# A change to a kernel

A Trainium2 kernel in raw Bass for eight cores. Each change is traced through the code before it is run; then its result is given, and at the end why.

## The inputs

The reference program's inputs, by name, type and shape, before any split over the cores:

~~~text
x: float32 [16, 56, 56, 384]
L0_conv_w_h: float32 [384, 384]
L0_conv_b_h: float32 [384]
L0_conv_w_c: float32 [384, 384]
L0_conv_b_c: float32 [384]
L0_conv_w_r1: float32 [384, 96]
L0_conv_b_r1: float32 [96]
L0_conv_w_r2: float32 [96, 1152]
L0_conv_b_r2: float32 [1152]
L0_conv_w_p: float32 [384, 384]
L0_conv_b_p: float32 [384]
~~~

## The kernel

This version passes the check below. Parts that the changes do not touch are left out, as marked.

~~~python
import numpy as np
import concourse.bass as bass
from concourse import mybir
from contextlib import ExitStack
WINDOW_W, WINDOW_C = 5, 20
LOW, HIGH = WINDOW_C // 2, WINDOW_C - WINDOW_C // 2 - 1
SHIFT_PERIOD = 8
SHIFTS = (-2, -1, 0, 1, 2, 1, 0, -1)
MOVED = tuple(r for r in range(SHIFT_PERIOD) if SHIFTS[r])
STILL = tuple(r for r in range(SHIFT_PERIOD) if not SHIFTS[r])
GROUPS = 32
EPS = 1e-5
TINY = 2.0 ** -63
P = 128
CORES = 8
ERF_TOP = (-2.72614225801306e-10, 2.77068142495902e-08, -2.10102402082508e-06, -5.69250639462346e-05,
           -7.34990630326855e-04, -2.95459980854025e-03, -1.60960333262415e-02)
ERF_LOW = (0.0, 0.0, -1.45660718464996e-05, -2.13374055278905e-04, -1.68282697438203e-03,
           -7.37332916720468e-03, -1.42647390514189e-02)
def geometry(shape):
    B, H, W, C = shape
    g = dict(B=B, H=H, W=W, C=C, KT=C // P, NPX=H * W, ROWS=8)
    g["PITCH"] = W + 2
    g["CHUNKS"] = H // g["ROWS"]
    g["CPX"] = g["ROWS"] * W
    return g
def edge_rows(C):
    KT, rows, at = C // P, [], 0
    for k in range(KT - 1):
        rows.append((k, P - LOW, LOW, at))
        at += LOW
    for k in range(1, KT):
        rows.append((k, 0, HIGH, at))
        at += HIGH
    return rows, at
def channel_slabs(C):
    KT, each = C // P, P // SHIFT_PERIOD
    def block(t, r):
        return [t * P + q * SHIFT_PERIOD + r for q in range(each)]
    last = [block(KT - 1, r) for r in MOVED]
    more = SHIFT_PERIOD - len(MOVED)
    slabs = [sum([block(t, r) for r in MOVED] + last[more * t:more * (t + 1)], []) for t in range(KT - 1)]
    rest = sum(last[more * (KT - 1):], [])
    return slabs, rest, [c for c in range(C) if c % SHIFT_PERIOD in STILL]
def constant_blob(g):
    C, KT, W, H = g["C"], g["KT"], g["W"], g["H"]
    blobs, at = ([], []), {}
    def put(name, a, blob=0):
        full = np.zeros((P, a.shape[1]), np.float32)
        full[:a.shape[0]] = a
        n = sum(b.shape[1] for b in blobs[blob])
        blobs[blob].append(full)
        at[name] = (n, n + a.shape[1])
    put("ident", np.eye(P))
    c = np.arange(C)
    per = C // GROUPS
    same = (c[:, None] // per == c[None, :] // per).astype(np.float64)
    for k in range(KT):
        for m in range(KT):
            if abs(k - m) <= 1:
                put(f"group{k}{m}", same[k * P:(k + 1) * P, m * P:(m + 1) * P], 1)
    slabs, rest, _ = channel_slabs(C)
    for m, members in enumerate(slabs + [3 * rest]):
        for k in range(KT):
            near = same[k * P:(k + 1) * P][:, members]
            if near.any():
                put(f"slab{k}{m}", np.pad(near, ((0, 0), (0, P - len(members)))), 1)
    box = ((c[:, None] >= c[None, :] - LOW) & (c[:, None] <= c[None, :] + HIGH)).astype(np.float64)
    put("band32", box[0:P, 0:P])
    rows, _ = edge_rows(C)
    for m in range(KT):
        edge = np.zeros((P, P))
        for k, first, count, row in rows:
            if abs(k - m) == 1:
                part = box[k * P + first:k * P + first + count, m * P:(m + 1) * P]
                edge[row:row + count] = part
                edge[P // 2 + row:P // 2 + row + count] = part
        put(f"edge{m}", edge, 1)
    w = np.r_[0:WINDOW_W // 2, W - WINDOW_W // 2:W]
    taps = np.minimum(w + WINDOW_W // 2, W - 1) - np.maximum(w - WINDOW_W // 2, 0) + 1
    put("taps", np.repeat(taps[None, :] / WINDOW_W, P, 0))
    s = np.array(SHIFTS)[np.arange(P) % SHIFT_PERIOD]
    lost = np.stack([s <= -1, s <= -2, s >= 2, s >= 1], 1).astype(np.float64)
    put("lost", lost / (H * W))
    put("lost_share", (lost.sum(1) / H)[:, None])
    put("erf", np.repeat(np.stack([ERF_TOP, ERF_LOW], 1).reshape(1, -1), P, 0))
    consts, ones = (np.concatenate(b, 1) for b in blobs)
    ones = np.ascontiguousarray(ones).view(np.uint16)[:, 1::2]
    return [np.ascontiguousarray(consts), np.ascontiguousarray(ones).view(np.float32)], at
class Steps:
    def __init__(self, eng, sem, per_image, image):
        self.eng, self.sem, self.per, self.base, self.k = eng, sem, per_image, per_image * image, 0
    def __call__(self, ins):
        self.k += 1
        ins.then_inc(self.sem, 1)
    def settle(self):
        self.eng.wait_ge(self.sem, self.base + self.k)
    def then(self, ins):
        self(ins)
        self.settle()
    def end(self):
        assert self.k == self.per, (self.k, self.per)
def build(nc, g, at, xT, whT, whsT, wcT, w_p, w_r1, w_r2, b_h, b_c, b_p, b_r1, b_r2, blob, ones, outT):
    f32, f16, bf16 = mybir.dt.float32, mybir.dt.float16, mybir.dt.bfloat16
    ALU, ACT, AX = mybir.AluOpType, mybir.ActivationFunctionType, mybir.AxisListType
    B, H, W, C, KT, NPX = (g[k] for k in ("B", "H", "W", "C", "KT", "NPX"))
    ROWS, CHUNKS, CPX, PITCH = (g[k] for k in ("ROWS", "CHUNKS", "CPX", "PITCH"))
    assert B == 2
    CQ = w_r1.shape[1]
    BANK = 512
    HALO = 2 * W
    SLAB = ROWS * PITCH
    LEAD = WINDOW_W
    WS = 64.0
    GM = KT * CHUNKS
    NF = 2 * KT
    SLOT = (0, 1, 2, 0, 1, 2, 1)
    SLOTS = 3
    USES = [SLOT.count(s) for s in range(SLOTS)]
    slabs, rest, still = channel_slabs(C)
    FULL, REST = len(slabs), len(rest)
    REST_K = 3 * REST
    NH = FULL * P + REST_K
    EACH = P // SHIFT_PERIOD
    STILL_AT, STILL_STEP = STILL[0], STILL[1] - STILL[0]
    XG0, XG1, XH, XA = 14, 13, 14, 11
    READS = (6, 5, 4, 0, 1, 2, 3)
    STAGED = (4, 5, 6)
    AHEAD = 2
    EDGES, EDGE_N = edge_rows(C)
    LOWROW = P // 2
    EDGE_K = LOWROW + EDGE_N
# ... lines 133 to 135 left out
    with ctx:
        def sb(name, shape, dt=f32):
            return ctx.enter_context(nc.sbuf_tensor(name, shape, dt))
        def sem(name):
            return ctx.enter_context(nc.semaphore(name))
# ... lines 141 to 164 left out
        spare_x = sb("spare_x", [P, KT, CPX])
        edge = sb("edge", [P, 2, 2, SLAB])
        ratios = [wh[:, :, 0:CPX],
                  wcc[:, :, :, :].rearrange("p s t c -> p (s t c)")[:, 0:KT * CPX].rearrange("p (t n) -> p t n", t=KT),
# ... lines 169 to 213 left out
        ps_m = [ctx.enter_context(nc.psum_tensor(f"ps_m{s}", [P, BANK], f32)) for s in range(2)]
        ps_num = [ctx.enter_context(nc.psum_tensor(f"ps_num{s}", [P, BANK], f32)) for s in range(KT)]
        ps_den = [ctx.enter_context(nc.psum_tensor(f"ps_den{s}", [P, BANK], f32)) for s in range(2)]
        ps_p = ctx.enter_context(nc.psum_tensor("ps_p", [P, BANK], f32))
# ... lines 218 to 220 left out
        S_N, E_N = 2 * KT * SLAB, 2 * SLAB
        XG_N = 2 * KT * (LEAD + SLAB)
        second = [spare[:, 4 * S_N + e * XG_N:4 * S_N + (e + 1) * XG_N].bitcast(f32).rearrange("p (t n) -> p t n", t=KT)
                  for e in range(2)]
        def rows_buffer(done):
            return second if done >= CHUNKS and (done - CHUNKS) % 2 == 0 else (xg, xq)
        def rows_last(done):
            if done == CHUNKS:
                return 0
            return done if done < CHUNKS else done - 1
        buffers = [(sums[:, b, :, :, :], edge[:, b, :, :]) for b in range(2)]
        for b in range(2):
            a, e = b * 2 * S_N, b * 2 * E_N
            buffers.append((spare[:, a:a + 2 * S_N].bitcast(f32).rearrange("p (q t n) -> p q t n", q=2, t=KT),
                            spare_edge[:, e:e + 2 * E_N].bitcast(f32).rearrange("p (q n) -> p q n", q=2)))
        def buffer(done):
            return buffers[done % 2 if done < CHUNKS else (2, 3, 1, 0)[(done - CHUNKS) % 4]]
        def last_use(done):
            return max((d for d in range(done) if buffer(d)[0] is buffer(done)[0]), default=None)
        def lent(t, start, n, parts=P):
            return x1T[0:parts, t, start:start + n]
        def by_tile(a):
            return a.rearrange("p (t n) -> p t n", t=KT)
# ... lines 244 to 246 left out
        def k(name, parts=P):
            a, b = at[name]
            return cst[0:parts, a:b]
        def k16(name):
            a, b = at[name]
            return one16[:, a:b]
# ... lines 253 to 259 left out
        def rows_of(a, lead):
            return a[:, lead:lead + SLAB].rearrange("p (r w) -> p r w", w=PITCH)[:, :, 0:W]
        def all_rows(t):
            return t[:, :, LEAD:LEAD + SLAB].rearrange("p t (r w) -> p t r w", w=PITCH)[:, :, :, 0:W]
        def high(a):
            return a.bitcast(bf16).rearrange("p (n h) -> p n h", h=2)[:, :, 1]
        def windows(a):
            return a.rearrange("p (r w) -> p r w", w=PITCH)[:, :, WINDOW_W // 2:WINDOW_W // 2 + W]
        def shifted(eng, slot, times):
            eng.wait_ge(s_sh[slot], 16 * len(MOVES) * times)
            eng.wait_ge(s_shr[slot], 16 * len(REST_MOVES) * times)
        def folded(c):
            return (REST_K if c == FULL else P), (KT + c if c < KT else c - KT)
        def staged(img, d):
            return img > 0 and d in STAGED
        def x_chunk(img, d, part):
            if staged(img, d):
                return stg[:, STAGED.index(d), :, part, :]
            return hl[:, :, part, HALO + d * CPX:HALO + (d + 1) * CPX]
        def x_loaded(img, c):
            return xin[:, c % 2, :, :] if img else first_x[c]
        def x1_all(img, c):
            if img and c < AHEAD:
                return xin[:, c, :, :]
            a = (c - AHEAD if img else c) * CPX
            return x1T[:, :, a:a + CPX]
        def x1_chunk(img, kt, c):
            return x1_all(img, c)[:, kt, :]
        def ratio(done):
            return ratios[done % len(ratios)]
# ... lines 290 to 329 left out
        s_hx = sem("means_ready")
        s_h = sem("hidden_product")
        s_gel = sem("gelu_ready")
        s_a = sem("logits")
        s_am = sem("logits_less_max")
        s_ae = sem("exponentials")
        s_g = sem("gates_ready")
        s_gh = sem("gated_high_written")
        s_gl = sem("gated_low_written")
        s_gc = sem("w_c_gated")
        s_gz = sem("still_channels_added")
        s_b = sem("bias_product")
        s_br = sem("bias_ready")
        s_f = sem("fold_product")
        s_fd = sem("fold_diagonal")
        s_fh = sem("fold_high")
        s_fl = sem("fold_low")
        s_mm = sem("projected")
        s_yb = sem("mean_taken_off")
        s_me = sem("x1_written")
        s_st1 = sem("x1_stats_written")
        s_stc = sem("staged_copied")
        s_xg = sem("xg_written")
        s_xp = sem("xg_written_by_pool")
        s_s = sem("sums_written")
        s_q = sem("squares_written")
        s_qw = sem("square_sums_written")
        s_tap = sem("cut_windows_scaled")
        s_sq = sem("sums_squared")
        s_e = [sem(f"edges_copied{b}") for b in range(2)]
        s_el = sem("edges_low_written")
        s_den = sem("den_ready")
        s_num = sem("num_ready")
        s_ln = sem("log_written")
        s_rec = sem("reciprocal_written")
        s_rat = sem("ratio_written")
        s_st = [sem(f"x1_stored{c}") for c in range(CHUNKS)]
        s_acc = [sem(f"ratio_added{b}") for b in range(len(ratios))]
        s_last = sem("last_ratio_added")
        def wait(eng, s, value):
            if value > 0:
                eng.wait_ge(s, value)
        ROUND_READ = ("read:0 read:1 read:2 read:3 read:4 read:5 read:6 moments0 lost norm0 hidden gate bias",)
        ROUND_FOLD = ("fold:0 fold:1 fold:2 fold:3 fold:4 fold:5",)
        ROUND_FIRST = (
            "project:0.0 keep:0.0 read:0 project:0.1 keep:0.1 project:0.2 keep:0.2 read:1",
            "project:1.0 keep:1.0 read:2 project:1.1 keep:1.1 project:1.2 keep:1.2",
            "project:2.0 keep:2.0 read:3 project:2.1 keep:2.1 project:2.2 keep:2.2",
            "project:3.0 keep:3.0 read:4 project:3.1 keep:3.1 read:5 project:3.2 keep:3.2",
            "project:4.0 keep:4.0 read:6 project:4.1 keep:4.1 moments0 lost project:4.2 keep:4.2",
            "project:5.0 keep:5.0 norm0 project:5.1 keep:5.1 project:5.2 keep:5.2 hidden",
            "project:6.0 keep:6.0 gate shift:2 project:6.1 keep:6.1 bias project:6.2 keep:6.2",
        )
        ROUND_BOTH = (
            "staged moments1 fold:0 fold:1 norm1 norm:0 fold:2 fold:3 window:0 fold:4 fold:5 energy:0 project:0.0 "
            "keep:0.0 project:0.1 keep:0.1 window:1 edge:0 project:0.2 keep:0.2 energy:1",
        ) + tuple(
            f"tile:{c}.0 tile:{c}.1 window:{c + 2} tile:{c}.2 project:{c + 1}.0 keep:{c + 1}.0 edge:{c + 1} "
            f"energy:{c + 2} project:{c + 1}.1 keep:{c + 1}.1 project:{c + 1}.2 keep:{c + 1}.2"
            for c in range(CHUNKS - 1))
        LEFT = CHUNKS - 1
        ROUND_LAST = (
            f"moments1 tile:{LEFT}.0@1 norm1 norm:0 window:0 norm:1 energy:0 window:1 norm:2 "
            f"tile:{LEFT}.1@1 edge:0 energy:1 tile:{LEFT}.2@1 window:2 norm:3 tile:0.0 energy:2 edge:1",
            "tile:0.1 window:3 norm:4 tile:0.2 energy:3 edge:2",
        ) + tuple(f"tile:{c}.0 window:{c + 3} norm:{c + 4} tile:{c}.1 energy:{c + 3} tile:{c}.2 edge:{c + 2}"
                  for c in range(1, CHUNKS))
        BY_CHUNK = ("norm", "window", "energy", "edge", "tile")
        def items(words, i):
            for word in " ".join(words).split():
                word, _, img = word.partition("@")
                what, _, at_ = word.partition(":")
                c, _, n = at_.partition(".")
                c, n = int(c or 0), int(n or 0)
                if what not in BY_CHUNK or c < CHUNKS:
                    yield (what, c, n), int(img or i)
        def rounds(do):
            for words, i in ((ROUND_READ, -1), (ROUND_FOLD, 0), (ROUND_FIRST, 0), (ROUND_BOTH, 1), (ROUND_LAST, 2)):
                for it, img in items(words, i):
                    do(it, img)
        PARTED = [(wr2, wr16[:, 0, :], wr16[:, 1, :]), (wp_in, wp16[:, :, 0, :], wp16[:, :, 1, :])]
        EARLY = 2
        BY_ACT = 1
        BY_POOL = (0, 1, 2, 4, 5, 6)
        block = ctx.enter_context(nc.Block())
        def shift(eng, i, c, moves, ready):
            same = [d for d in range(CHUNKS) if SLOT[d] == SLOT[c]]
            prev = [d for d in same if d < c]
            if prev:
                eng.wait_ge(s_mm, GM * i + KT * (prev[-1] + 1))
            elif i:
                eng.wait_ge(s_mm, GM * (i - 1) + KT * (same[-1] + 1))
            for place, row, parts, tiles, src_parts in moves:
                a = HALO + c * CPX - SHIFTS[place] * W
                eng.dma_start(sh[row:row + EACH, SLOT[c], parts, 2:2 + CPX],
                              hl[place:P:SHIFT_PERIOD, tiles, src_parts, a:a + CPX]).then_inc(ready[SLOT[c]], 16)
        MOVES, REST_MOVES = [], []
        for j, place in enumerate(MOVED):
            MOVES.append((place, j * EACH, slice(0, 2 * FULL), slice(0, FULL), slice(0, 2)))
            slab, more = divmod(j, SHIFT_PERIOD - len(MOVED))
            if slab < FULL:
                MOVES.append((place, (len(MOVED) + more) * EACH, slice(2 * slab, 2 * slab + 2), FULL, slice(0, 2)))
            else:
                for copy, part in enumerate((0, 0, 1)):
                    REST_MOVES.append((place, copy * REST + more * EACH, 2 * FULL, FULL, part))
        def shifts(eng, what, c, n, i, moves, ready):
            if what == "moments0" and i < 0:
                eng.wait_ge(s_pf, CHUNKS)
                eng.wait_ge(s_pl, len(BY_POOL))
# ... lines 439 to 447 left out
            elif what == "staged":
                shift(eng, i, 1, moves, ready)
            elif what == "project" and n == KT - 1:
                for d in [d for d in range(c + 1, CHUNKS) if SLOT[d] == SLOT[c]][:1]:
                    if i:
# ... lines 453 to 455 left out
        def _(sp):
            def load_x(c):
                sp.dma_start(first_x[c], x_v[0, READS[c]]).then_inc(s_x0[c], 16)
            def load_w(dst, src, ready):
                sp.dma_start(dst, src.rearrange("(t p) n -> p t n", p=P)).then_inc(ready, 16)
            for c in range(4):
                load_x(c)
            load_w(wh_in, whT, s_w)
            load_w(wr1, w_r1, s_w)
            for c in range(4, CHUNKS):
                load_x(c)
            sp.dma_start(cst[:, :], blob).then_inc(s_const, 16)
            sp.dma_start(one16[:, :].bitcast(f32), ones).then_inc(s_one, 16)
            load_w(wc[:, :, :], wcT, s_wc)
            for n, b in enumerate((b_h, b_c, b_p)):
                sp.dma_start(cols[:, n, :], b.rearrange("(t p) -> p t", p=P),
                             allow_slow_non_contiguous=True).then_inc(s_bias, 16)
            sp.dma_start(br1[:, :], b_r1.rearrange("(p o) -> p o", o=1),
                         allow_slow_non_contiguous=True).then_inc(s_bias, 16)
            sp.dma_start(wr2, w_r2).then_inc(s_w2, 16)
            sp.dma_start(br2[:, :, :], b_r2.rearrange("(t p s) -> p t s", p=P, s=3)).then_inc(s_bias, 16)
            load_w(wp_in, w_p, s_wp)
            load_w(wh[:, :, :], whsT, s_ws)
            def do(it, i):
                what, c, n = it
                if what == "read" and i >= 0 and c + 2 < CHUNKS:
                    img = i + 1
                    sp.wait_ge(s_pf, CHUNKS * img + c + 1)
                    sp.dma_start(xin[:, c % 2, :, :], x_v[img, READS[c + 2]]).then_inc(s_x[c % 2], 16)
                elif what == "fold" and i == 0 and c == NF - 1:
                    sp.wait_ge(s_f, NF)
                    for r in range(2):
                        sp.dma_start(xin[:, r, :, :], x_v[1, READS[r]]).then_inc(s_x[r], 16)
                elif what == "staged":
                    sp.wait_ge(s_mm, GM * i)
                    for m, d in enumerate(STAGED):
                        a = HALO + d * CPX
                        sp.dma_start(hl[:, :, :, a:a + CPX], stg[:, m, :, :, :]).then_inc(s_stc, 16)
                elif what == "energy":
                    done = CHUNKS * (i - 1) + c
                    if i == B:
                        sp.wait_ge(s_zero, 4 + 2 + 2)
                    wait(sp, s_el, done - 1)
                    sp.wait_ge(s_sq, done + 1)
                    sp.wait_ge(s_tap, done + 1)
                    for kt, first, count, row in EDGES:
                        sp.dma_start(buffer(done)[1][row:row + count, :, :],
                                     buffer(done)[0][first:first + count, :, kt, :]).then_inc(s_e[done % 2], 16)
                elif what == "keep" and n == KT - 1:
                    sp.wait_ge(s_me, GM * i + KT * (c + 1))
                    sp.dma_start(out_v[i, c], x1_all(i, c)).then_inc(s_st[c], 16)
                shifts(sp, what, c, n, i, MOVES, s_sh)
            rounds(do)
            for c in range(CHUNKS):
                sp.wait_ge(s_st[c], 16 * B)
            for b in range(len(ratios)):
                sp.wait_ge(s_acc[b], 16 * len(range(b, CHUNKS * B - 1, len(ratios))))
            sp.wait_ge(s_last, 16 * KT)
        def rows_free(eng, done):
            wait(eng, s_q, rows_last(done))
            wait(eng, s_s, KT * rows_last(done))
            if done == CHUNKS:
                eng.wait_ge(s_zero, 4 + 2 + 2)
        def rows_ready(eng, done, kt):
            last = done - CHUNKS
            if done == 0:
                eng.wait_ge(s_xp, kt + 1)
            elif last < 0:
                eng.wait_ge(s_xg, KT * (done - 1) + kt + 1)
            elif kt < BY_ACT:
                eng.wait_ge(s_xg, KT * (CHUNKS - 1) + BY_ACT * last + kt + 1)
            else:
                eng.wait_ge(s_xp, KT + (KT - BY_ACT) * last + kt - BY_ACT + 1)
        def normalise(ops, i, c, tiles, ready):
            done = CHUNKS * (i - 1) + c
            for kt in tiles:
                ops.tensor_scalar(rows_of(rows_buffer(done)[0][:, kt], LEAD),
                                  x1_chunk(i - 1, kt, c).rearrange("p (r w) -> p r w", w=W),
                                  rs1[:, kt:kt + 1], nb1[:, kt:kt + 1], ALU.mult, ALU.add).then_inc(ready, 1)
        @block.gpsimd
        def _(pool):
            nc.gpsimd.memset(tinyc[:, :], TINY).then_inc(s_zero, 1)
            nc.gpsimd.memset(xg[:, :, :], 0.0).then_inc(s_zero, 1)
            nc.gpsimd.memset(xq[:, :, :], 0.0).then_inc(s_zero, 1)
            nc.gpsimd.memset(edge[:, :, :, :], 0.0).then_inc(s_zero, 1)
            def do(it, i):
                what, c, n = it
                if what == "moments1" and i == B:
                    pool.wait_ge(s_mm, GM * B)
                    for free in [*second, *(ed for _, ed in buffers[2:])]:
                        nc.gpsimd.memset(free, 0.0).then_inc(s_zero, 1)
                elif what == "norm":
                    pool.wait_ge(s_c1, XG1 * i)
                    rows_free(pool, CHUNKS * (i - 1) + c)
                    normalise(nc.gpsimd, i, c, range(BY_ACT if i == B else 0, KT), s_xp)
                elif what == "tile" and CHUNKS * (i - 1) + c == CHUNKS * B - 1:
                    done = CHUNKS * (i - 1) + c
                    pool.wait_ge(s_rat, KT * done + n + 1)
                    pool.wait_ge(s_st[c], 16 * i)
                    pool.dma_start(out_v[i - 1, c][:, n, :], ratio(done)[:, n, :], accum_op=ALU.add).then_inc(s_last, 16)
                elif what == "tile" and n == KT - 1:
                    done = CHUNKS * (i - 1) + c
                    pool.wait_ge(s_rat, KT * (done + 1))
                    pool.wait_ge(s_st[c], 16 * i)
                    pool.dma_start(out_v[i - 1, c], ratio(done), accum_op=ALU.add).then_inc(s_acc[done % len(ratios)], 16)
                elif what == "read" and i < 0:
                    if c in BY_POOL:
                        pool.wait_ge(s_hi, c + 1)
                        nc.gpsimd.tensor_tensor(x_chunk(0, READS[c], 1), first_x[c], x_chunk(0, READS[c], 0),
                                                ALU.subtract).then_inc(s_pl, 1)
                elif what == "norm0" and i < 0:
                    for n, (src, hi, lo) in enumerate(PARTED):
                        pool.wait_ge(s_wsc, n + 1)
                        pool.wait_ge(s_whi, n + 1)
                        nc.gpsimd.tensor_tensor(lo, src, hi, ALU.subtract).then_inc(s_wlo, 1)
                shifts(pool, what, c, n, i, REST_MOVES, s_shr)
            rounds(do)
        def rstd_start(act, s_v, s_l, s_r, var, lnv, rs, i):
            act.wait_ge(s_v, i + 1)
            nc.scalar.activation(lnv[:, :], var[:, :], ACT.Ln).then_inc(s_l, 1)
            act.wait_ge(s_l, i + 1)
            nc.scalar.activation(rs[:, :], lnv[:, :], ACT.Exp, scale=-0.5).then_inc(s_r, 1)
        @block.scalar
        def _(act):
            nc.scalar.preload_act_table_set("natural_log_exp_and_others")
            def part_high(n):
                src, hi, _ = PARTED[n]
                nc.scalar.activation(hi, src, ACT.Copy, scale=WS).then_inc(s_whi, 1)
            def part_scale(n):
                src, _, _ = PARTED[n]
                nc.scalar.activation(src, src, ACT.Copy, scale=WS).then_inc(s_wsc, 1)
            def branch(s, dst, f):
                act.wait_ge(s_sR, s + 1)
                nc.scalar.activation(dst[:, :, :], by_tile(ps_num[s][:, 0:KT * CQ]), ACT.Copy,
                                     scale=f).then_inc(s_rw, 1)
            def do(it, i):
# ... lines 592 to 634 left out
                elif what == "fold":
                    if c < KT:
                        act.wait_ge(s_f, NF * i + c + 1)
                    else:
                        act.wait_ge(s_fd, KT * i + c - KT + 1)
                    n, q = folded(c)
                    nc.scalar.activation(w16[0:n, i, c, 0, :], fold_ps[c % len(fold_ps)][0:n, 0:C], ACT.Copy,
                                         scale=rsw[0:n, q:q + 1]).then_inc(s_fh, 1)
                elif what == "read":
                    img, d = i + 1, READS[c]
                    if img:
                        act.wait_ge(s_x[c % 2], 16 * (c // 2 + 1))
                    else:
                        act.wait_ge(s_x0[c], 16)
                    if img and c == 0:
                        act.wait_ge(s_pl, len(BY_POOL))
                        act.wait_ge(s_pf, CHUNKS)
                    if img and not staged(img, d):
                        act.wait_ge(s_mm, GM * i + KT * (d + 1))
                        for e in ((0, 1) if d == 0 else (d + 1,)):
                            nth = sum(1 for f in range(e) if SLOT[f] == SLOT[e])
                            shifted(act, SLOT[e], (USES[SLOT[e]] * i + nth + 1))
                    nc.scalar.copy(x_chunk(img, d, 0), x_loaded(img, c)).then_inc(s_hi, 1)
                    if i < 0 and c == CHUNKS - 1:
                        branch(0, r_h, 2.0)
                elif what == "keep":
                    m = KT * c + n
                    act.wait_ge(s_mm, GM * i + m + 1)
                    if c == 0:
                        act.wait_ge(s_yb, KT * i + n + 1)
                    if n == 0 and i and c >= AHEAD:
                        act.wait_ge(s_st[c - AHEAD], 16)
                        if c == AHEAD:
                            act.wait_ge(s_xp, KT)
                        else:
                            act.wait_ge(s_xg, KT * (c - AHEAD))
                    a = 1 if c == 0 else 0
                    nc.scalar.activation(x1_chunk(i, n, c), ps_m[m % 2][:, a:a + CPX], ACT.Identity, bias=yb[:, n:n + 1],
                                         scale=1.0 / WS).then_inc(s_me, 1)
                elif what == "norm" and i == B:
                    act.wait_ge(s_c1, XG1 * B)
                    done = CHUNKS * (i - 1) + c
# ... lines 677 to 681 left out
                elif what == "window":
                    done = CHUNKS * (i - 1) + c
                    for kt in range(KT):
                        rows_ready(act, done, kt)
                    wait(act, s_qw, KT * rows_last(done))
                    normed, squares = rows_buffer(done)
                    nc.scalar.activation(all_rows(squares), all_rows(normed), ACT.Square).then_inc(s_q, 1)
                elif what == "energy":
                    done = CHUNKS * (i - 1) + c
                    act.wait_ge(s_s, KT * (done + 1))
                    S = buffer(done)[0][:, 0, :, :]
                    nc.scalar.activation(S, S, ACT.Square).then_inc(s_sq, 1)
                elif what == "tile":
                    done = CHUNKS * (i - 1) + c
                    m = KT * done + n
                    act.wait_ge(s_den, m + 1)
                    if n == 0:
                        if done == 0:
                            act.wait_ge(s_gl, NF * B)
                            act.wait_ge(s_mm, GM)
                        wait(act, s_acc[done % len(ratios)], 16 * (done // len(ratios)))
                    r = ratio(done)[:, n, :]
                    nc.scalar.activation(r, ps_den[m % 2][:, 0:CPX], ACT.Ln, bias=tinyc[:, :],
# ... lines 705 to 709 left out
        def newton(step, var, rs, tmp):
            step.then(nc.vector.tensor_tensor(tmp[:, :], rs[:, :], rs[:, :], ALU.mult))
            step.then(nc.vector.scalar_tensor_tensor(tmp[:, :], var[:, :], -0.5, tmp[:, :], ALU.mult, ALU.mult))
            step.then(nc.vector.scalar_tensor_tensor(rs[:, :], tmp[:, :], 1.5, rs[:, :], ALU.add, ALU.mult))
        @block.vector
        def _(dve):
            chains = {}
            def bias_sum():
                dve.wait_ge(s_bias, 16 * 5)
                nc.vector.tensor_scalar(bias2[:, :], cols[:, 0, :], 2.0, None, ALU.mult).then_inc(s_sRc, 1)
                dve.wait_ge(s_sRc, 1)
                nc.vector.tensor_tensor(bias2[:, :], bias2[:, :], cols[:, 1, :], ALU.add).then_inc(s_sRc, 1)
            def setup():
                dve.wait_ge(s_sR, 3)
                nc.vector.tensor_tensor(hconst[:, :], hc_ps, br1[:, :], ALU.add).then_inc(s_sRc, 1)
                dve.wait_ge(s_sRc, 3)
            def in_parts(step, mp):
                halves = high(mp[:, :, :, :].rearrange("p t k s -> p (t k s)")).rearrange(
                    "p (t k s) -> p t k s", k=3, s=2)
                step.then(nc.vector.tensor_tensor(mp[:, :, 1, :], mp[:, :, 0, :], halves[:, :, 0, :], ALU.subtract))
                return nc.vector.tensor_tensor(mp[:, :, 2, :], mp[:, :, 1, :], halves[:, :, 1, :], ALU.subtract)
            def joined(step, gs, ps):
                step.then(nc.vector.tensor_reduce(gs[:, :, :], ps.rearrange("p m (k s) -> p m s k", s=2), AX.X,
                                                  ALU.add))
                step.then(nc.vector.tensor_scalar(gs[:, :, :], gs[:, :, :], GROUPS / C, None, ALU.mult))
            def moments(step, st, mp, tmp):
                for kt in range(KT):
                    ins = nc.vector.bn_aggr(mp[:, kt, 0, :], st[:, kt, :, :].rearrange("p c s -> p (c s)"))
                step.then(ins)
                step.then(nc.vector.tensor_tensor(tmp[:, 0:KT], mp[:, :, 0, 0], mp[:, :, 0, 0], ALU.mult))
                step.then(nc.vector.tensor_tensor(mp[:, :, 0, 1], mp[:, :, 0, 1], tmp[:, 0:KT], ALU.add))
            def do(it, i):
                what, c, n = it
                if what == "read":
                    img, d, m = i + 1, READS[c], CHUNKS * (i + 1) + c
                    src = x_loaded(img, c)
                    dve.wait_ge(*((s_x[c % 2], 16 * (c // 2 + 1)) if img else (s_x0[c], 16)))
                    for kt in range(KT):
                        ins = nc.vector.bn_stats(st0[:, kt, d, :], src[:, kt, :])
                    if d in (0, CHUNKS - 1):
                        e, a = (0, 0) if d == 0 else (2, CPX - 2 * W)
                        ins = nc.vector.tensor_reduce(rows[:, :, e:e + 2], src[:, :, a:a + 2 * W].rearrange(
                            "p t (r w) -> p t r w", w=W), AX.X, ALU.add)
# ... lines 753 to 771 left out
                elif what == "norm0":
                    img = i + 1
                    step = chains["x"]
                    dve.wait_ge(s_g0, img + 1)
                    wait(dve, s_br, img)
                    joined(step, gs0, stat_ps)
                    step.then(nc.vector.tensor_tensor(var0[:, :], gs0[:, :, 0], gs0[:, :, 0], ALU.mult))
# ... lines 779 to 860 left out
                elif what == "bias":
                    dve.wait_ge(s_b, i + 2)
                    wait(dve, s_yb, KT * (i + 1))
                    nc.vector.tensor_reduce(bsum[:, :], b_ps, AX.X, ALU.add).then_inc(s_bs, 1)
                    dve.wait_ge(s_bs, 2 * (i + 1) + 1)
# ... lines 866 to 869 left out
                elif what == "fold":
# ... lines 871 to 878 left out
                    n, q = folded(c)
                    a, b, part = (REST, 2 * REST, 0) if c == FULL else (0, n, 1)
                    nc.vector.scalar_tensor_tensor(w16[a:b, i, c, part, :], m[a:b, 0:C], rsw[a:b, q:q + 1],
                                                   w16[a:b, i, c, 0, :], ALU.mult, ALU.subtract).then_inc(s_fl, 1)
                elif what == "keep":
                    m = KT * c + n
                    if c == 0:
                        dve.wait_ge(s_mm, GM * i + m + 1)
                        wait(dve, s_me, GM * i)
                        dve.wait_ge(s_br, i + 1)
                        nc.vector.tensor_scalar(yb[:, n:n + 1], ps_m[m % 2][:, 0:1], -1.0 / WS, bsum[:, n:n + 1],
# ... lines 890 to 913 left out
                elif what == "window":
                    done = CHUNKS * (i - 1) + c
                    if 0 < done < CHUNKS:
                        rows_free(dve, done)
                        normalise(nc.vector, i, c, range(KT), s_xg)
                    if done < 2:
                        dve.wait_ge(s_stc, 16 * len(STAGED))
                    elif last_use(done) is not None:
                        dve.wait_ge(s_num, KT * (last_use(done) + 1))
                    for kt in range(KT):
                        rows_ready(dve, done, kt)
                        normed = rows_buffer(done)[0]
                        nc.vector.tensor_tensor_scan(buffer(done)[0][:, 0, kt, :], normed[:, kt, LEAD:LEAD + SLAB],
                                                     normed[:, kt, 0:SLAB], 0.0, ALU.add, ALU.subtract).then_inc(s_s, 1)
                elif what == "energy":
                    done = CHUNKS * (i - 1) + c
                    dve.wait_ge(s_q, done + 1)
                    squares = rows_buffer(done)[1]
                    for kt in range(KT):
                        nc.vector.tensor_tensor_scan(buffer(done)[0][:, 1, kt, :], squares[:, kt, LEAD:LEAD + SLAB],
                                                     squares[:, kt, 0:SLAB], 0.0, ALU.add, ALU.subtract).then_inc(s_qw, 1)
                    dve.wait_ge(s_qw, KT * (done + 1))
                    cut = buffer(done)[0][:, 1, :, :].rearrange("p t (r w) -> p (t r) w", w=PITCH)
                    for side in range(2):
                        a = WINDOW_W // 2 + side * (W - 2)
                        ins = nc.vector.tensor_tensor(
                            cut[:, :, a:a + 2], cut[:, :, a:a + 2],
                            k("taps")[:, 2 * side:2 * side + 2].unsqueeze(1).to_broadcast([P, KT * ROWS, 2]), ALU.mult)
                    ins.then_inc(s_tap, 1)
                elif what == "edge":
                    done = CHUNKS * (i - 1) + c
                    dve.wait_ge(s_e[done % 2], 16 * len(EDGES) * (done // 2 + 1))
                    up, down = (buffer(done)[1][a:a + LOWROW, :, :].rearrange("p q n -> p (q n)") for a in (0, LOWROW))
                    nc.vector.tensor_tensor(high(down), up, high(up), ALU.subtract).then_inc(s_el, 1)
                elif what == "tile":
                    m = KT * (CHUNKS * (i - 1) + c) + n
                    dve.wait_ge(s_num, m + 1)
                    dve.wait_ge(s_rec, m + 1)
                    r = ratio(CHUNKS * (i - 1) + c)[:, n, :]
                    nc.vector.scalar_tensor_tensor(r, ps_num[n][:, 0:CPX], TINY, r, ALU.add,
                                                   ALU.mult).then_inc(s_rat, 1)
            rounds(do)
        @block.tensor
        def _(pe):
            def group_moments(dst, mp, kinds):
                for q, (kind, m) in enumerate((kind, m) for kind in kinds for m in range(KT)):
                    near = [t for t in range(KT) if f"{kind}{t}{m}" in at]
                    for t in near:
                        last = nc.tensor.matmul(dst[:, q, :], k16(f"{kind}{t}{m}"),
                                                high(mp[:, t, :, :].rearrange("p k s -> p (k s)")),
                                                start=(t == near[0]), stop=(t == near[-1]))
                return last
            def branch(s, src):
                for n in range(KT):
                    for t in range(KT):
                        last = nc.tensor.matmul(ps_num[s][:, n * CQ:(n + 1) * CQ], src[:, t, n * P:(n + 1) * P],
                                                wr1[:, t, :], start=(t == 0), stop=(t == KT - 1))
                last.then_inc(s_sR, 1)
            def bank(done, n, q):
                return (ps_den[(KT * done + n) % 2] if q else ps_num[n])[:, 0:CPX]
            def own_channels(done, n, q):
                m = KT * done + n
                if q:
                    wait(pe, s_ln, m - 1)
                else:
                    wait(pe, s_rat, m - KT + 1)
                nc.tensor.matmul(bank(done, n, q), k("band32"), windows(buffer(done)[0][:, q, n, :]), start=True,
                                 stop=False)
            def near_channels(done, n, q):
                edges = buffer(done)[1]
                nc.tensor.matmul(bank(done, n, q), k16(f"edge{n}")[0:EDGE_K, :], windows(high(edges[0:EDGE_K, q, :])),
                                 start=False, stop=True).then_inc(s_den if q else s_num, 1)
            pe.wait_ge(s_w, 16 * 2)
            branch(0, wh_in)
            def do(it, i):
                what, c, n = it
                if what == "norm0":
                    pe.wait_ge(s_one, 16)
                    pe.wait_ge(s_m0, i + 2)
                    group_moments(stat_ps, mp0, ("group", "slab")).then_inc(s_g0, 1)
                    if i < 0:
                        pe.wait_ge(s_wc, 16)
                        branch(1, wc)
                        pe.wait_ge(s_sRc, 2)
                        for t in range(KT):
                            last = nc.tensor.matmul(hc_ps, wr1[:, t, :], bias2[:, t:t + 1], start=(t == 0),
                                                    stop=(t == KT - 1))
                        last.then_inc(s_sR, 1)
                elif what == "norm1":
                    pe.wait_ge(s_m1, i)
                    group_moments(stat1_ps, mp1, ("group",)).then_inc(s_g1, 1)
                elif what == "hidden":
                    pe.wait_ge(s_hx, i + 2)
                    pe.wait_ge(s_rw, 2)
                    for s, r in enumerate((r_h, r_c)):
                        for t in range(KT):
                            last = nc.tensor.matmul(h_ps, r[:, t, :], hx[:, s, t:t + 1],
                                                    start=(s == 0 and t == 0), stop=(s == 1 and t == KT - 1))
                    last.then_inc(s_h, 1)
                elif what == "gate":
                    pe.wait_ge(s_gel, i + 2)
                    pe.wait_ge(s_wlo, 1)
                    for m in range(KT):
                        w = wr16[:, :, m * 3 * P:(m + 1) * 3 * P].rearrange("p k (c s) -> p k c s", s=3)
                        for s in range(3):
                            for part in range(2):
                                last = nc.tensor.matmul(a_ps[:, m, s, :], w[:, part, :, s], gel16[:, :],
                                                        start=(part == 0), stop=(part == 1))
                    last.then_inc(s_a, 1)
                elif what == "bias":
                    pe.wait_ge(s_wlo, len(PARTED))
                    pe.wait_ge(s_ca, XA * (i + 2))
                    for m in range(KT):
                        for t in range(KT):
                            for part in range(2):
                                last = nc.tensor.matmul(b_ps[:, m, :], wp16[:, t, part, m * P:(m + 1) * P], u16[:, t, :],
                                                        start=(t == 0 and part == 0), stop=(t == KT - 1 and part == 1))
                    last.then_inc(s_b, 1)
                elif what == "fold":
                    s, kt = c // KT, c % KT
                    pe.wait_ge(s_wlo, len(PARTED))
                    pe.wait_ge(s_gl, NF * i + KT * (s + 1))
                    wait(pe, s_fl, NF * i + max(0, c - len(fold_ps) + 1))
                    left, (rows_n, _) = (gated_h, gated_c)[s], folded(c)
                    terms = [(t, lp, rp) for t in range(KT) for lp, rp in ((0, 0), (0, 1), (1, 0))]
                    for e, (t, lp, rp) in enumerate(terms):
                        last = nc.tensor.matmul(fold_ps[c % len(fold_ps)][0:rows_n, 0:C],
                                                left[:, t, lp, kt * P:kt * P + rows_n], wp16[:, t, rp, :],
                                                start=(e == 0), stop=(e == len(terms) - 1))
                    last.then_inc(s_f, 1)
                elif what == "project":
                    m = KT * c + n
                    wait(pe, s_me, GM * i + m - 1)
                    if n == 0:
                        nth = sum(1 for e in range(c) if SLOT[e] == SLOT[c])
                        shifted(pe, SLOT[c], (USES[SLOT[c]] * i + nth + 1))
                        if c == 0:
                            pe.wait_ge(s_pad, i + 1)
                            pe.wait_ge(s_pf, CHUNKS * (i + 1))
                            pe.wait_ge(s_pl, len(BY_POOL))
                        if c == STAGED[0]:
                            wait(pe, s_stc, 16 * len(STAGED) * i)
                    e = 1 if c == 0 else 0
                    a = HALO + c * CPX
                    terms = [(f, wpart, xpart) for f in range(NF) for wpart, xpart in ((0, 0), (1, 0), (0, 1))
                             if f != FULL or wpart == xpart]
                    for t, (f, wpart, xpart) in enumerate(terms):
                        if m == 0 and wpart == xpart:
                            pe.wait_ge(s_fl, NF * i + f + 1)
                        k_rows, _ = folded(f)
                        rhs = (sh[0:k_rows, SLOT[c], 2 * f + xpart, 2 - e:2 + CPX] if f < KT
                               else hl[:, f - KT, xpart, a - e:a + CPX])
                        last = nc.tensor.matmul(ps_m[m % 2][:, 0:CPX + e], w16[0:k_rows, i, f, wpart, n * P:(n + 1) * P],
                                                rhs, start=(t == 0), stop=(t == len(terms) - 1))
                    last.then_inc(s_mm, 1)
                elif what == "tile":
                    done = CHUNKS * (i - 1) + c
                    if n == 0:
                        pe.wait_ge(s_sq, done + 1)
                        pe.wait_ge(s_tap, done + 1)
                        if done == 0:
                            pe.wait_ge(s_fl, NF * B)
                        for m in range(EARLY if done == CHUNKS else 0):
                            for q in (1, 0):
                                own_channels(done, m, q)
                        pe.wait_ge(s_el, done + 1)
                    for q in (1, 0):
                        if done != CHUNKS or n >= EARLY:
                            own_channels(done, n, q)
                        near_channels(done, n, q)
            rounds(do)
def kernel(x, L0_conv_w_h, L0_conv_b_h, L0_conv_w_c, L0_conv_b_c, L0_conv_w_r1, L0_conv_b_r1, L0_conv_w_r2,
           L0_conv_b_r2, L0_conv_w_p, L0_conv_b_p):
    import concourse.bacc as bacc
    from concourse.bass_utils import run_bass_kernel_spmd
    x = np.asarray(x)
    B, H, W, C = x.shape
    per = B // CORES
    g = geometry((per, H, W, C))
    (blob, ones), at = constant_blob(g)
    xT = np.ascontiguousarray(x.reshape(B, H * W, C).transpose(0, 2, 1))
    slabs, rest, still = channel_slabs(C)
    in_slabs = np.array(sum(slabs, []) + 3 * rest + still)
    shared = dict(whT=np.asarray(L0_conv_w_h).T, whsT=np.asarray(L0_conv_w_h)[in_slabs].T,
                  wcT=np.asarray(L0_conv_w_c).T, w_p=L0_conv_w_p, w_r1=L0_conv_w_r1,
                  w_r2=L0_conv_w_r2, b_h=L0_conv_b_h, b_c=L0_conv_b_c, b_p=L0_conv_b_p, b_r1=L0_conv_b_r1,
                  b_r2=L0_conv_b_r2, blob=blob, ones=ones)
    shared = {name: np.ascontiguousarray(a) for name, a in shared.items()}
    cores = [dict(xT=np.ascontiguousarray(xT[c * per:(c + 1) * per]), **shared) for c in range(CORES)]
    nc = bacc.Bacc("TRN2", target_bir_lowering=False, num_devices=CORES)
    args = {name: nc.dram_tensor(f"in_{name}", a.shape, mybir.dt.from_np(a.dtype), kind="ExternalInput").ap()
            for name, a in cores[0].items()}
    args["outT"] = nc.dram_tensor("out_xT", (per, C, H * W), mybir.dt.float32, kind="ExternalOutput").ap()
    build(nc, g, at, **args)
    arrays = [{f"in_{name}": a for name, a in one.items()} for one in cores]
    done = run_bass_kernel_spmd(nc, arrays, core_ids=list(range(CORES))).results
# ... lines 1110 to 1112 left out
~~~

## The check

Each version is built for the chip and then run in the instruction-level simulator with its race detector on. The run must end, and the outputs must be finite and agree with the reference within bounds. A version can fail by a data race, a semaphore race, a deadlock, NaN or inf, wrong values, a read of memory that it has not written, or a refusal by the build. The simulator fills memory that was never written with NaN and refuses most reads of bytes that still belong to an earlier tile.

## Change 1, to the kernel above

~~~diff
--- before.py
+++ after.py
@@ -76,6 +76,7 @@
                 edge[row:row + count] = part
                 edge[P // 2 + row:P // 2 + row + count] = part
         put(f"edge{m}", edge, 1)
+        put(f"near{m}", edge[:P // 2])
     w = np.r_[0:WINDOW_W // 2, W - WINDOW_W // 2:W]
     taps = np.minimum(w + WINDOW_W // 2, W - 1) - np.maximum(w - WINDOW_W // 2, 0) + 1
     put("taps", np.repeat(taps[None, :] / WINDOW_W, P, 0))
@@ -495,7 +496,7 @@
                     done = CHUNKS * (i - 1) + c
                     if i == B:
                         sp.wait_ge(s_zero, 4 + 2 + 2)
-                    wait(sp, s_el, done - 1)
+                    wait(sp, s_el, min(done - 1, CHUNKS))
                     sp.wait_ge(s_sq, done + 1)
                     sp.wait_ge(s_tap, done + 1)
                     for kt, first, count, row in EDGES:
@@ -940,7 +941,7 @@
                             cut[:, :, a:a + 2], cut[:, :, a:a + 2],
                             k("taps")[:, 2 * side:2 * side + 2].unsqueeze(1).to_broadcast([P, KT * ROWS, 2]), ALU.mult)
                     ins.then_inc(s_tap, 1)
-                elif what == "edge":
+                elif what == "edge" and i < B:
                     done = CHUNKS * (i - 1) + c
                     dve.wait_ge(s_e[done % 2], 16 * len(EDGES) * (done // 2 + 1))
                     up, down = (buffer(done)[1][a:a + LOWROW, :, :].rearrange("p q n -> p (q n)") for a in (0, LOWROW))
@@ -981,8 +982,13 @@
                                  stop=False)
             def near_channels(done, n, q):
                 edges = buffer(done)[1]
-                nc.tensor.matmul(bank(done, n, q), k16(f"edge{n}")[0:EDGE_K, :], windows(high(edges[0:EDGE_K, q, :])),
-                                 start=False, stop=True).then_inc(s_den if q else s_num, 1)
+                if done < CHUNKS:
+                    last = nc.tensor.matmul(bank(done, n, q), k16(f"edge{n}")[0:EDGE_K, :],
+                                            windows(high(edges[0:EDGE_K, q, :])), start=False, stop=True)
+                else:
+                    last = nc.tensor.matmul(bank(done, n, q), k(f"near{n}", EDGE_N), windows(edges[0:EDGE_N, q, :]),
+                                            start=False, stop=True)
+                last.then_inc(s_den if q else s_num, 1)
             pe.wait_ge(s_w, 16 * 2)
             branch(0, wh_in)
             def do(it, i):
@@ -1076,7 +1082,10 @@
                         for m in range(EARLY if done == CHUNKS else 0):
                             for q in (1, 0):
                                 own_channels(done, m, q)
-                        pe.wait_ge(s_el, done + 1)
+                        if i < B:
+                            pe.wait_ge(s_el, done + 1)
+                        else:
+                            pe.wait_ge(s_e[done % 2], 16 * len(EDGES) * (done // 2 + 1))
                     for q in (1, 0):
                         if done != CHUNKS or n >= EARLY:
                             own_channels(done, n, q)
~~~

### Trace

1. The hunks, in order.
 - `constant_blob`: adds `near{m}` for three m, the upper 64 rows of `edge`, to blob 0 (fp32, loaded into `cst`).
 - SP `energy`: the wait on `s_el` becomes `min(done - 1, CHUNKS)`. It guards the edge DMAs that increment `s_e[done % 2]`.
 - DVE `edge`: runs only for `i < B`. For i = 2 its `s_e` wait, its low-part write and its `s_el` increment go.
 - `near_channels`: for `done >= CHUNKS`, one fp32 matmul on `near{n}` and `edges[0:EDGE_N]`.
 - PE `tile`: for i = B, it waits on `s_e[done % 2]` instead of `s_el`.

2. Numbers. `SLOT` has 7 entries, so CHUNKS = 7. The printed rounds use n = 0..2, so KT = 3 and B = 2. LOW = 10 and HIGH = 9, which gives EDGE_N = 20 + 18 = 38 and EDGE_K = 102. EDGES has 2 + 2 = 4 entries, so each `done` adds 64 to its `s_e`. Image index i = 1 covers done 0..6 and i = 2 covers done 7..13. `tile:6.x@1` has i = 1, hence done 6.

3. Is the new constant right? Each `near{m}` is 128 columns, 1536 B per partition for three of them. `put` pads it to 128 rows. Its rows 0..37 hold the box weights in the same row order as the DMA destinations. `k(f"near{n}", EDGE_N)` reads `cst[0:38]`, loaded by the same DMA as `band32`, which the PE uses earlier in the same group. The allocation of `cst` is in left-out lines, so a space total cannot be formed. Nothing printed points at a shortage.

4. Is the new matmul legal? Stationary is fp32 [38, 128] and moving is fp32 [38, 8, 56], 448 columns within one bank. Both start at partition 0. `own_channels` already puts fp32 operands into this bank. The group begins with `start=True` in `own_channels` and continues with `start=False`, so it adds where the bits are set. For done 7 the EARLY openings m = 0, 1 go to `ps_den[1]`, `ps_den[0]`, `ps_num[0]` and `ps_num[1]`, all distinct banks. The full fp32 value replaces the high plus low parts, so the numbers agree. Legal and equal in value.

5. Are rows 0..37 written in full? The four DMAs cover rows 0-9, 10-19, 20-28 and 29-37, with both q and all SLAB elements. The low rows at 64.. are stale or zero for done >= 7, and no longer read. Closed.

6. Can a wait starve? `s_el` now ends at 7, from done 0..6. SP waits for 6 at done 7 and 7 at done 8..13, and both are reached. The PE for done 6 waits for 7. At done 7 the PE waits for `s_e[1]` >= 64·4 = 256: done 1, 3, 5, 7 give 256. At done 8, `s_e[0]` >= 320: 0, 2, 4, 6, 8 give 320. At done 13, `s_e[1]` >= 448: seven uses give 448. No deadlock from counts.

7. Edge buffer reuse. Done 10 uses buffer 0, last used by done 6. The DVE window for done 10 waits for `s_num` >= 21, then `s_s` leads to ACT `s_sq` >= 11, which SP waits for. PE matmuls complete in order and q = 0 is last, so done 6's reads are over. Done 9 on buffer 1 has done 5 likewise. Done 11 on buffer 2 waits for `s_num` >= 24. These destination reuses close, provided the PE's own waits mean what they say.

8. What did the removed guard do? Before, SP at `done` waited for `s_el` >= done - 1, which implies that DVE had passed its `s_e` wait for done - 2. So two sets on one `s_e` were never in flight together. The Trainium skill's DMA page warns that when two DMAs in flight share a semaphore, a wait can pass on the later one's early increments. Now each done from 8 on must be tested for another path.

9. Done 8 after done 6, both on `s_e[0]`: SP waits for `s_el` >= 7, so DVE has passed the wait for done 6. Closed.

10. Done 9 after done 7, both on `s_e[1]`: ROUND_LAST has `tile:0.0 energy:2`. ACT at `tile:0.0` waits for `s_den` >= 22, which the PE increments only after its wait `s_e[1]` >= 256. ACT then does the Square for done 9, and SP waits for `s_sq` >= 10. This chain orders done 7's completion before done 9's DMAs. Closed by `act.wait_ge(s_den, m + 1)`.

11. Done 10 after done 8, both on `s_e[0]`. The words are `tile:0.1 window:3 norm:4 tile:0.2 energy:3 edge:2`, then `tile:1.0 ...`. Here `energy:3` (done 10) comes before `tile:1.0` (done 8) on every engine. SP waits for `s_el` >= 7, `s_sq` >= 11 and `s_tap` >= 11.
 - ACT before that Square has waited for `s_den` up to 24, which is done 7, n = 2.
 - DVE has waited for `s_num` and `s_rec` up to 24, and its `edge:1` wait on `s_e[0]` is gone.
 - `last_use(10)` is 6, so the window wait is `s_num` >= 21 only.
 - The Pool's `norm:3` waits through `rows_free` on `s_q` and `s_s`, neither of which follows an edge DMA.
 - SP itself waits on no `s_e`.
 The PE's wait for 320 is only in `tile:1.0`, and nothing makes SP follow it.

12. Consequence: four DMAs of done 10 may add to `s_e[0]` while done 8's four are unfinished. At 256 plus part of done 8's 64, increments from done 10 can bring it to 320. The PE would then read `spare_edge` rows not yet landed. Being on one SP queue does not help, because the skill says completion is not FIFO per issuing engine.

13. Could time save it? The gap spans several chunk operations, so the values will most likely be right. A race detector, however, goes by order rather than by luck. Done 11 after done 9 has the same shape: `energy:4` follows only `tile:1.1`, ahead of `tile:2.0`. Done 12 (`energy:5` before `tile:3.0`) and done 13 repeat it.

14. Weighing: the operands, values, counts and buffer reuse hold. The fault is the cap on `s_el` together with the removed DVE wait. It is first met at done 10, where the wait for 320 on `s_e[0]` can be met by either set's increments. A data race on the edge rows follows only from that. The forecast is a semaphore race reported on `edges_copied0`.

Verdict before the run: it fails with a semaphore race (chance of passing: 7 in 100).

### Result

The version failed with a semaphore race.

~~~text
SemaphoreRace: SP (I-352) increments semaphore 180:edges_copied0 from 320 to 336 and is not ordered after PE (I-3320)'s wait for it >= 320, which can be met by SP (I-336) (incremented it to 272), SP (I-337) (incremented it to 288), SP (I-338) (incremented it to 304), SP (I-339) (incremented it to 320) and also by SP (I-337) (incremented it to 288), SP (I-338) (incremented it to 304), SP (I-339) (incremented it to 320) and this update: on hardware the wait may pass after either.
~~~

## Trying a fix

Step 11 found it: I-336 to I-339 are done 8's edge DMAs, I-352 is done 10's first, and PE I-3320 waits for 320 in `tile:1.0`. SP needs done - 2's full count before issuing; one wait there also covers done 11 to 13.

~~~diff
--- before.py
+++ after.py
@@ -498,4 +498,5 @@
                         sp.wait_ge(s_zero, 4 + 2 + 2)
                     wait(sp, s_el, min(done - 1, CHUNKS))
+                    wait(sp, s_e[done % 2], 16 * len(EDGES) * (done // 2))
                     sp.wait_ge(s_sq, done + 1)
                     sp.wait_ge(s_tap, done + 1)
~~~

At done 10 SP waits for 64 * 5 = 320, exactly the total of done 0, 2, 4, 6 and 8, so its increments follow those that the PE counts. Done 9, 11, 12 and 13 have the same arithmetic. The awaited DMAs are already issued and need nothing later from SP, so no deadlock arises. The remaining risk is a later fault that the first stop hid, in the fp32 matmul or in left-out lines; the traced reuses make that unlikely. Chance of passing: 90 in 100.

The patched version passed the check.

The run confirms that the count of `done` - 2, awaited on SP, orders all the later edge copies; the patched version was not run on a chip. This cures the fault and keeps DVE's i = 2 low-part work removed. It gives up overlap between copies of equal parity and holds SP's later DMAs behind that wait. Restoring only DVE's `s_e` wait in `edge` for i = 2 is another place, untested: SP would follow it through `s_tap`.

## Why change 1 failed

The deciding rule is that a wait on a DMA semaphore proves its own copies complete only if a later DMA's increments cannot help to meet it. The Trainium skill's DMA page gives the hardware side. Before the change, `wait(sp, s_el, done - 1)` together with DVE's `s_e` wait in `edge` kept two sets of edge copies on one `s_e` from being in flight together.

A chip is exposed too: that page reports stale reads where DMAs in flight share a semaphore, and HWDGE writes the unused 16 − k increments at issue. How often this timing occurs was not measured.

The trace in hindsight. The forecast was right, and steps 11 and 12 decided it. Recounted, they hold: `s_e[0]` stands at 256 before `done` 8 and at 320 after it, and both semaphores end at 448. The waits of `s_num` 21 and 24 for `done` 10 and 11, and `s_den` 22 in step 10, hold as well. Step 11's words that neither `s_q` nor `s_s` follows an edge DMA are too broad: the Pool's wait for `s_q` 9 follows the edge copies of `done` 6, through ACT's wait in `tile:6.0@1`. It does not follow those of `done` 8, which is what the step needs. Step 4's 448 columns rest on W = 56, and step 13's "most likely be right" is a guess. Step 3's open doubt on space is settled: the version was built and reached the simulator. The further pairs in step 13 (11 after 9, 12 after 10, 13 after 11) are ordered in the patched version by the same SP line, and the fp32 matmul on `near{n}` passed with it.

To carry over. When a consumer's wait on a DMA semaphore moves to another engine or a guard is capped, check for each reuse that the issuing engine follows a wait proving the previous set on that semaphore complete; buffer-reuse waits do not by themselves prove it.
